# A change to a kernel

A Trainium2 kernel in raw Bass for eight cores. Each change is traced through the code before it is run; then its result is given, and at the end why.

## The inputs

From the reference program:

~~~python
kernel_name = 'mk_seq_postln_d1_jaxref_1024_9dcb24'
def setup_inputs(seed: int = 0):
    np.random.seed(seed)
    _w = jnp.asarray
    def _L0_attn_setup():
        import jax, jax.numpy as jnp
        import numpy as np
        B, S, D = (4, 2048, 1024)
        key = jax.random.key(seed)
        k1, k2 = jax.random.split(key)
        x = jax.random.normal(k1, (B, S, D), dtype=jnp.float32)
        W = jax.random.normal(k2, (2 * D, D), dtype=jnp.float32) * 0.02
        return {'x': x, 'W': W}
    _L0_attn_in = _L0_attn_setup()
    def _L0_ffn_setup():
        import jax, jax.numpy as jnp
        import numpy as np
        DIM = 1024
        def _reference_tuple_inner(x, W_r, W_k, W_v, mu_r, mu_k):
            B, T, C = x.shape
            x_prev = jnp.concatenate([jnp.zeros((B, 1, C), x.dtype), x[:, :-1, :]], axis=1)
            xr = mu_r * x + (1.0 - mu_r) * x_prev
            xk = mu_k * x + (1.0 - mu_k) * x_prev
            r = jax.nn.sigmoid(jnp.einsum('btc,dc->btd', xr, W_r))
            k = jnp.einsum('btc,dc->btd', xk, W_k)
            k_act = jnp.square(jax.nn.relu(k))
            out = r * jnp.einsum('btc,dc->btd', k_act, W_v)
            new_state = x[:, -1, :]
            return (out, new_state)
        key = jax.random.key(seed)
        ks = jax.random.split(key, 6)
        B, T, C = (8, 2048, DIM)
        x = jax.random.normal(ks[0], (B, T, C), dtype=jnp.float32)
        s = 1.0 / np.sqrt(C)
        W_r = jax.random.uniform(ks[1], (C, C), jnp.float32, -s, s)
        W_k = jax.random.uniform(ks[2], (C, C), jnp.float32, -s, s)
        W_v = jax.random.uniform(ks[3], (C, C), jnp.float32, -s, s)
        mu_r = jax.random.uniform(ks[4], (C,), jnp.float32)
        mu_k = jax.random.uniform(ks[5], (C,), jnp.float32)
        return {'x': x, 'W_r': W_r, 'W_k': W_k, 'W_v': W_v, 'mu_r': mu_r, 'mu_k': mu_k}
    _L0_ffn_in = _L0_ffn_setup()
    _d = {
        "L0_attn_x": _L0_attn_in["x"],
        "L0_attn_W": _L0_attn_in["W"],
        "L0_ffn_W_r": _L0_ffn_in["W_r"],
        "L0_ffn_W_k": _L0_ffn_in["W_k"],
        "L0_ffn_W_v": _L0_ffn_in["W_v"],
        "L0_ffn_mu_r": _L0_ffn_in["mu_r"],
        "L0_ffn_mu_k": _L0_ffn_in["mu_k"],
    }
    _x0 = _d["L0_attn_x"]
    _d["L0_attn_x"] = jax.random.normal(jax.random.fold_in(jax.random.key(seed), 1), (8, 2048, 1024), dtype=_x0.dtype)
    del _x0
    return _d
~~~

## The kernel

This version passes the check below. Parts that the changes do not touch are left out, as marked.

~~~python
import contextlib
import itertools
import numpy as np
import concourse.bass as bass
import concourse.mybir as mybir
from concourse.bass_utils import run_bass_kernel_spmd
F32 = mybir.dt.float32
BF16 = mybir.dt.bfloat16
AF = mybir.ActivationFunctionType
ALU = mybir.AluOpType
AX = mybir.AxisListType
S, D = 2048, 1024
# ... lines 13 to 16 left out
KB = 1024
# ... lines 18 to 22 left out
POS = {q: p for p, q in enumerate(ORDER)}
def build_program():
    nc = bass.Bass("TRN2", target_bir_lowering=False)
    def din(name, shape):
        return nc.dram_tensor(name, shape, F32, kind="ExternalInput").ap()
# ... lines 28 to 33 left out
    y_d = nc.dram_tensor("y", [S, D], F32, kind="ExternalOutput").ap()
    x1_d = nc.dram_tensor("x1", [S, D], F32, kind="Internal").ap()
    x1t_d = nc.dram_tensor("x1t", [D, S + 128], F32, kind="Internal").ap()
    wc_d = nc.dram_tensor("wc", [3, 2, 7, 512, 512], BF16, kind="Internal").ap()
    ka_d = nc.dram_tensor("ka", [D, S], F32, kind="Internal").ap()
    r_d = nc.dram_tensor("r", [S, D], F32, kind="Internal").ap()
    q_d = nc.dram_tensor("q", [D, S], F32, kind="Internal").ap()
    s0_d = nc.dram_tensor("s0", [128, 8192], BF16, kind="Internal").ap()
    vs_d = nc.dram_tensor("vs", [2, 2, 128, 4096], BF16, kind="Internal").ap()
# ... lines 43 to 48 left out
    oA, oB, oC, oD, oE, oF, oG = 0, 32 * KB, 64 * KB, 96 * KB, 128 * KB, 160 * KB, 176 * KB
    oST = 192 * KB
    oX = oST + NST * STG_B + 16
    oM = oX + 4 * KB
    XT = [hilo("XT0", 8, 512, oA), hilo("XT1", 8, 512, oB), hilo("XT2", 8, 512, oC), hilo("XT3", 8, 512, oE)]
    V = [hilo("V0", 4, 1024, oA + 16 * KB), hilo("V1", 4, 1024, oB + 16 * KB),
         hilo("V2", 4, 1024, oC + 16 * KB), hilo("V3", 4, 1024, oF)]
    XQ = [hilo("XQ0", 8, 512, oE + 16 * KB), hilo("XQ1", 8, 512, oE),
          hilo("XQ2", 8, 512, oE + 16 * KB), hilo("XQ3", 8, 512, oG)]
    STA = at("STA", [128, NST * 516], F32, oST)
    STG = [STA[:, i * 516:i * 516 + 513] for i in range(NST)]
    FOUR = [STA.rearrange("p (s w) -> p s w", w=516)[:, 0:4, 0:512],
            at("STB", [128, 2048], F32, oB + 16 * KB).rearrange("p (s w) -> p s w", w=512)]
    XS1 = at("XS1", [128, 4096], F32, oE + 16 * KB).rearrange("p (s w) -> p s w", w=512)
    def slots(name, offs):
        return [at(f"{name}{m}", [128, 4096], BF16, o).rearrange("p (h c w) -> p h c w", h=2, w=512)
                for m, o in enumerate(offs)]
    WQ = [[at(f"WQ{i}{n}", [128, 1024], BF16, (oD + i * 4 * KB if i < 6 else oB + i * 4 * KB) + e * 2 * KB)
           for e, n in enumerate("HL")] for i in range(NCH)]
    def two(name, off):
        return at(name, [128, 8192], BF16, off).rearrange("p (m h c w) -> p m h c w", m=2, h=2, w=512)
    WY01, WY36, WY45 = two("WY01", oF), two("WY36", oE + 16 * KB), two("WY45", oC + 16 * KB)
    WY = [WY01[:, 0], WY01[:, 1], slots("WY2", [oD + 24 * KB])[0], WY36[:, 0], WY45[:, 0], WY45[:, 1], WY36[:, 1]]
    WKS = [at(f"WKS{n}", [128, 512], F32, (oC, oE)[n // 8] + n % 8 * 2 * KB) for n in range(16)]
    SBF = [at(f"SBF{e}", [128, 8192], BF16, o) for e, o in enumerate([oD, oG])]
    SB = [[tuple(b[:, p * 2048 + h * 1024:p * 2048 + (h + 1) * 1024].rearrange("p (m w) -> p m w", w=256)
                 for h in range(2)) for p in range(4)] for b in SBF]
    QSN = [at(f"QSN{i}", [128, 512], F32, oD + 16 * KB + i * 2 * KB) for i in range(3)]
    QOUT = [at(f"QOUT{i}", [128, 512], F32, o) for i, o in enumerate([oD + 22 * KB, oX, oX + 2 * KB])]
    QFIRST = [at(f"QFIRST{i}", [128, 512], F32, oE + i * 2 * KB) for i in range(8)]
    HL = [at(f"HL{i}", [128, 1024], BF16, oB + 24 * KB + i * 2 * KB).rearrange("p (h w) -> p h w", w=512)
          for i in range(4)]
    WS = [at(f"WS{i}", [128, 2048], F32, oG + i * 8 * KB).rearrange("p (s w) -> p s w", w=512) for i in range(2)]
    PROB = at("PROB", [128, 2048], F32, oD)
    PROBS = at("PROBS", [128, 512], F32, oD + 28 * KB)
    PH = [at(f"PH{i}", [128, 1024], BF16, o) for i, o in enumerate([oD + 24 * KB, oD + 26 * KB, oST + 4 * STG_B])]
    PT = [at(f"PT{i}", [128, 1024], BF16, o)
          for i, o in enumerate([oD + 8 * KB, oD + 10 * KB, oD + 30 * KB, oX, oX + 2 * KB])]
    Z = [at(f"Z{i}", [128, 1024], F32, oD + 12 * KB + i * 4 * KB) for i in range(2)]
    XTS = [at(f"XTS{i}", [128, 512], F32, oD + 20 * KB + i * 2 * KB) for i in range(2)]
    def several(name, n, w, off):
        return at(name, [128, n * w], BF16, off).rearrange("p (m w) -> p m w", w=w)
# ... lines 91 to 104 stand in the diff
    AC = [[(seven(f"AC{b}{p}H", 256, o), seven(f"AC{b}{p}L", 256, o + 3584)) for p, o in enumerate(offs)]
          for b, offs in enumerate([[oD + 24 * KB, oC + 8 * KB, oC + 15 * KB, oC + 22 * KB],
                                    [oE, oE + 7 * KB, oB + 8 * KB, oB + 15 * KB]])]
    TP = [at(f"TP{i}", [128, 1024], F32, o) for i, o in enumerate([oD + 4 * KB, oB, oB + 4 * KB, oD + 16 * KB])]
    SU = [at(f"SU{i}", [128, 1024], F32, o) for i, o in enumerate([oX, oD])]
    SN = [at(f"SN{i}", [128, 512], F32, o) for i, o in enumerate([oE + 14 * KB, oC + 29 * KB, oD + 4 * KB])]
    OUT = [at(f"OUT{i}", [128, 512], F32, o) for i, o in enumerate([oD + 6 * KB, oB + 22 * KB, oST + 4 * STG_B])]
    RR = [at(f"RR{i}", [128, 1024], F32, oA + o * KB) for i, o in enumerate([0, 4, 24, 28, 8, 12])]
    X1 = [at(f"X1_{i}", [128, 1024], F32, o)
          for i, o in enumerate([oA + 16 * KB, oA + 20 * KB, oB + 24 * KB, oB + 28 * KB, oD + 8 * KB, oD + 12 * KB])]
# ... lines 115 to 136 left out
    ZERO = at("ZERO", [128, 512], F32, oC + 24 * KB)
    PS = [nc.alloc_psum_tensor(f"ps{i}", [128, 512], F32).ap() for i in range(8)]
    stack = contextlib.ExitStack()
    def sem(name):
        return stack.enter_context(nc.semaphore(name))
    ld_c = sem("ld_c")
    ld_x0 = [sem(f"ld_x0{i}") for i in range(2)]
    ld_h = [sem(f"ld_h{i}") for i in range(2)]
    ld_f = [sem(f"ld_f{i}") for i in range(2)]
    ld_st = [sem(f"ld_st{i}") for i in range(NST)]
# ... lines 147 to 157 stand in the diff
    ld_pt = [sem(f"ld_pt{i}") for i in range(5)]
    st_o = [sem(f"st_o{i}") for i in range(3)]
    ld_r, ld_x1, st_y = ([sem(f"{n}{i}") for i in range(NROW)] for n in ("ld_r", "ld_x1", "st_y"))
    pe_p, pe_s, pe_t, pe_pv = sem("pe_p"), sem("pe_s"), sem("pe_t"), sem("pe_pv")
    pe_m = {m: sem(f"pe_m{m}") for m in range(1, 8)}
    pe_v = sem("pe_v")
    v_step, v_st, v_p, v_pt = sem("v_step"), sem("v_st"), sem("v_p"), sem("v_pt")
    v_negm, v_z, v_var, v_x1 = sem("v_negm"), sem("v_z"), sem("v_var"), sem("v_x1")
    v_wp, v_ts, v_w, v_mx, v_ac = sem("v_wp"), sem("v_ts"), sem("v_w"), sem("v_mx"), sem("v_ac")
    v_k, v_x, v_xs, v_sl = sem("v_k"), sem("v_x"), sem("v_xs"), sem("v_sl")
    vv = sem("vv")
    a_k, a_x, a_t, a_s, a_q, av_u1 = sem("a_k"), sem("a_x"), sem("a_t"), sem("a_s"), sem("a_q"), sem("av_u1")
    v_c = {k: sem(f"v_c{k}") for k in (11, 22, 21, 12)}
    v_u = {k: sem(f"v_u{k}") for k in (2, 3, 4)}
    v_last = sem("v_last")
    v_rm, v_y, v_init = sem("v_rm"), sem("v_y"), sem("v_init")
    a_st, a_p, a_pt, a_exp, a_xt = sem("a_st"), sem("a_p"), sem("a_pt"), sem("a_exp"), sem("a_xt")
    a_w, a_mx, a_ac, a_u1, a_y = sem("a_w"), sem("a_mx"), sem("a_ac"), sem("a_u1"), sem("a_y")
    a_re, a_ka, a_sig = sem("a_re"), sem("a_ka"), sem("a_sig")
    a_sm, a_nm, a_sq = sem("a_sm"), sem("a_nm"), sem("a_sq")
    g_rs, g_nb, g_s, g_add = sem("g_rs"), sem("g_nb"), sem("g_s"), sem("g_add")
    g_step = sem("g_step")
# ... lines 180 to 182 left out
    CH = []
    N = {}
    def add(name, items):
        N[name] = (len(CH), len(CH) + len(items))
# ... lines 187 to 191 left out
    def mixed(x):
        tt, p = 3 - x % 16 // 4, x % 4
        add(f"m{x}", [("m", x1t_d[c * 128:(c + 1) * 128, tt * 512 + 127:tt * 512 + 640], 2 * x + e)
                      for e, c in enumerate((p + 4, p))])
# ... lines 196 to 198 left out
    add("xq1a", [xs(q_d, 1, cc, XQ[1]) for cc in range(4)])
    add("xq1b", [xs(q_d, 1, cc, XQ[1]) for cc in range(4, 8)])
    for x in range(32):
        mixed(x)
    def ring_place(n):
        return n % NST if n < N["m0"][0] else (n - N["m0"][0]) % 4
    PLACE, NTH, OLD, last, times = [], [], [], {}, {}
    for n in range(len(CH)):
        i = ring_place(n)
        PLACE.append(i)
        OLD.append(last.get(i))
        last[i] = n
        times[i] = times.get(i, 0) + 1
        NTH.append(times[i])
    def landed(wait, n):
        wait(ld_st[PLACE[n]], 16 * NTH[n])
    n_plain = list(itertools.accumulate(1 if c[0] == "st" else 0 for c in CH))
    def plain(n):
# ... lines 217 to 232 stand in the diff
        return FOURS.index([f for f in FOURS if f[0:3] == (kind, a, half)][0])
    def four_landed(wait, n):
        wait(ld_f[FOURS[n][3]], 64 * NTH4[n])
    def pieces(k):
        kind, u = WU[k]
        if kind == "u" and u >= EARLY:
            return WS[u % 2]
        return FOUR[FOURS[four(kind, u)][3]]
    def x_at(t, p, kind="x"):
        if t == 1 and kind == "x":
            return XS1[:, p * 2:p * 2 + 2, :]
        n = four(kind, t, p // 2)
# ... lines 245 to 247 left out
    SORDER = [(0, "x"), (3, "x"), (2, "s"), (1, "s")]
    def s_unit(i):
        t, kind = SORDER[i // 4]
        return t, i % 4, kind
# ... lines 252 to 256 left out
    def plain_parts(k):
        kind, p = WU[k]
        if kind == "wv":
            return [((0, 2), WY01[:, :, 0, p, :], WY01[:, :, 1, p, :]),
                    ((2, 3), WY[2][:, 0, p, :], WY[2][:, 1, p, :])]
        h, l = UO_P[uo_at(p)]
        return [((0, 3), h, l)]
    def sums_parts(k):
        kind, p = WU[k]
        if kind == "wv":
            return [((0, 2), WY36[:, :, 0, p, :], WY36[:, :, 1, p, :]),
                    ((2, 4), WY45[:, :, 0, p, :], WY45[:, :, 1, p, :])]
        h, l = UO_T[uo_at(p)]
        return [((0, 4), h, l)]
    def span(src, ab):
        return src[:, ab[0], :] if ab[1] - ab[0] == 1 else src[:, ab[0]:ab[1], :]
    WPOS = (0, 1, 2, 3, 5, 6, 4)
# ... lines 274 to 314 left out
    def q_out(n):
        return QFIRST[n] if n < 8 else QOUT[1 + n % 2]
    def G(q):
        return q // 4 + 1
    def first(q):
        return sum(G(p) for p in ORDER[:POS[q]])
# ... lines 321 to 324 left out
    def after(q):
        return ORDER[POS[q] + 1] if POS[q] < 15 else None
# ... lines 327 to 340 left out
    def there(q, g):
# ... lines 342 to 344 left out
        while p is not None and (G(p) <= g or (p > 3) != (q > 3)):
# ... lines 346 to 348 left out
    for k in range(40):
        i = k % 5 if k < first(7) else k % 2
        j = k % 2 if k < first(7) else 2
        PTI.append(i)
        OLDPT.append(lastt.get(i))
        NPT.append(1 if OLDPT[k] is None else NPT[OLDPT[k]] + 1)
        PHI.append(j)
        OLDPH.append(lasth.get(j))
# ... lines 357 to 383 left out
        elif k in (6, 7, 5):
# ... lines 385 to 397 left out
    def pair_free(wait, x):
# ... lines 399 to 404 left out
        elif x >= 4:
            wait(pe_s, 40)
        elif x > 0:
            wait(v_ac, 2 * x)
        else:
            wait(v_pt, first(8) + 3)
    def sync_program(sy):
        def load_pieces(u):
            if u < EARLY + 2:
                sy.wait_ge(pe_s, first(12) + 4)
            else:
                sy.wait_ge(v_w, ku(u) - 1)
            for k, d in enumerate(unit_of(u)):
                sy.dma_start(out=WS[u % 2][:, k, :], in_=d).then_inc(ld_u[u % 2], 16)
        def load(n):
            if OLD[n] is not None:
# ... lines 421 to 425 left out
            elif PLACE[n] == 0:
                sy.wait_ge(v_w, ku(6) + 1)
            dst = STG[PLACE[n]] if CH[n][0] == "m" else STG[PLACE[n]][:, 0:512]
            sy.dma_start(out=dst, in_=CH[n][1]).then_inc(ld_st[PLACE[n]], 16)
        def loads(name, a=0, b=None):
            n0, n1 = N[name]
            for n in range(n0 + a, n1 if b is None else n0 + b):
# ... lines 433 to 438 left out
        def load_four(n):
            kind, i, half, q = FOURS[n]
            if n > 1:
                kind0, i0, half0, _ = FOURS[OLD4[n]]
                if kind0 == "x" and i0 == 2:
                    sy.wait_ge(v_x, x_done(i0, 2 * half0 + 1))
                elif kind0 in ("x", "s"):
                    sy.wait_ge(v_sl, s_done(i0, half0))
                else:
                    sy.wait_ge(v_w, WU.index((kind0, i0)) + 1)
            if kind in ("x", "s"):
                src = [x_rows(i, c) for p in (2 * half, 2 * half + 1) for c in (p, p + 4)]
            elif kind == "wv":
                src = quarters(wv_d, i)
            else:
                src = unit_of(i)
            for k, d in enumerate(src):
                sy.dma_start(out=FOUR[q][:, k, :], in_=d).then_inc(ld_f[q], 16)
        def load_v(t):
            for h in range(2):
                dst = V[t][h].rearrange("p c w -> p (c w)")
                sy.dma_start(out=dst, in_=vs_d[t - 2, h, :, :]).then_inc(ld_v[t - 2], 16)
        def load_half(s, m, h, done):
            src = wc_d[s, h, WPOS[m], :, :].rearrange("(c p) w -> p c w", p=128)
            sy.dma_start(out=W[s][m][:, h], in_=src).then_inc(done, 16)
        def load_slot(s, m, done):
            for h in range(2):
                load_half(s, m, h, done)
        def load_unit(x):
            if x < 32:
                for n in range(*N[f"m{x}"]):
# ... lines 470 to 474 left out
            for e, c in enumerate((p + 4, p)):
                sy.dma_start(out=tp(x)[:, e * 512:(e + 1) * 512],
                             in_=ka_d[c * 128:(c + 1) * 128, t0:t0 + 512]).then_inc(ld_t[tp_at(x) - 1], 16)
        def store_out(o):
            b, (i, j, u) = o // 8, QUARTERS[o % 8]
            t0 = tokens(2 * b) + i * 256
            if b < 4:
                sy.wait_ge(a_ka, o + 1)
                r0 = j * 512 + u * 256
                dst = ka_d[r0:r0 + 256, t0:t0 + 256].rearrange("(t p) s -> p t s", p=128)
                sy.dma_start(out=dst, in_=OUT[o % 3].rearrange("p (t s) -> p t s", s=256)).then_inc(st_o[o % 3], 16)
            else:
                sy.wait_ge(a_sig, o - 32 + 1)
                dst = r_d[t0 + u * 128:t0 + u * 128 + 128, j * 512:(j + 1) * 512]
                sy.dma_start(out=dst, in_=OUT[o % 3]).then_inc(st_o[o % 3], 16)
# ... lines 490 to 511 left out
        for i, cc in enumerate(CC):
            sy.dma_start(out=FOUR[i // 4][:, i % 4, :], in_=x_rows(0, cc)).then_inc(ld_x0[i] if i < 2 else ld_k[i + 1], 16)
            load_k(2 * i)
            load_k(2 * i + 1)
        for p in range(4):
            for e in range(2):
                sy.dma_start(out=XS1[:, 2 * p + e, :], in_=x_rows(1, p + 4 * e)).then_inc(ld_h[p // 2], 16)
        sy.dma_start(out=IDN, in_=ident_d).then_inc(ld_c, 16)
        sy.dma_start(out=MASK, in_=mask_d).then_inc(ld_c, 16)
        sy.dma_start(out=MUR, in_=mur_d).then_inc(ld_c, 16)
# ... lines 522 to 534 stand in the diff
            sy.wait_ge(st_v[i], 64)
        sy.wait_ge(pe_v, v_made(7, 7))
        load_v(2)
        sy.wait_ge(pe_v, v_made(7, 2))
        load_v(3)
        loads("xq0", 5)
        loads("xq2", 0, 5)
        def turn(q, g):
            k, w = first(q) + g, wid(q, g)
            sy.wait_ge(v_pt, k + 1)
            if OLDPT[k] is not None:
                sy.wait_ge(pe_pv, OLDPT[k] + 1)
            sy.dma_start_transpose(out=PT[PTI[k]][:, 0:2 * w].rearrange("p (c s) -> p c s", s=128),
                                   in_=PH[PHI[k]][:, 0:2 * w]).then_inc(ld_pt[PTI[k]], 16)
        for q in ORDER:
            for g in range(G(q)):
                turn(q, g)
            if q in UNIT_A and UNIT_A[q] + 2 < 12:
                load_pieces(UNIT_A[q] + 2)
# ... lines 554 to 565 stand in the diff
                    sy.wait_ge(st_xt[i], 16 * (POS[11] + 1))
                sy.wait_ge(st_zero, 32)
                load_unit(0)
                load_unit(1)
            elif q == 8:
                load_slot(0, 0, ld_w[0])
                load_slot(0, 4, ld_w[0])
            elif q == 7:
                load_unit(2)
# ... lines 575 to 582 stand in the diff
                    sy.wait_ge(st_xt[i], 16 * (POS[7] + 1))
                load_unit(4)
                load_slot(0, 3, ld_wm)
            elif q == LAST:
                load_slot(0, 6, ld_wg)
                load_slot(0, 2, ld_wg)
        for x in (5, 6, 7):
            load_unit(x)
        for b in range(12):
            s = b // 4
            for u in range(2):
# ... lines 594 to 603 left out
                def store(k):
                    store_out(8 * b + k)
                    if k in (0, 2, 3, 5, 6) and b % 4 < 3:
                        i = 5 * (b % 4) + (0, 2, 3, 5, 6).index(k)
                        if i == 0 and b == 0:
                            sy.wait_ge(pe_pv, 40)
                            sy.wait_ge(pe_s, 40)
# ... lines 611 to 651 left out
    def gpsimd_program(gp):
        done = [0]
        def step(ins):
            ins.then_inc(g_step, 1)
            done[0] += 1
            gp.wait_ge(g_step, done[0])
        def load_z(q):
            gp.dma_start(out=Z[POS[q] % 2], in_=xtok_d[q * 128:(q + 1) * 128, :]).then_inc(ld_z[POS[q] % 2], 16)
        def rstd(m):
            if 16 <= m < 31:
                gp.wait_ge(a_sq, m - 15)
                if m >= 18:
                    gp.wait_ge(a_y, m - 17)
                step(gp.tensor_scalar(VE[m % 2], SQ[m % 2], 1.0 / D, EPS, op0=ALU.mult, op1=ALU.add))
            else:
                gp.wait_ge(v_var, m + 1 if m < 16 else 17)
            gp.tensor_tensor(RS[m % 2], VE[m % 2], NEGH, op=ALU.pow).then_inc(g_rs, 1)
            if 16 <= m < 31:
                gp.wait_ge(g_rs, m + 1)
                gp.tensor_tensor(NB[m % 2], NM[m % 2], RS[m % 2], op=ALU.mult).then_inc(g_nb, 1)
        def sums(x):
            if x < 32:
                gp.wait_ge(v_mx, 2 * x + 2)
            else:
                keys_landed(gp.wait_ge, x)
            if x < 5:
                if x > 0:
                    gp.wait_ge(v_ac, 2 * x)
                else:
                    gp.wait_ge(pe_pv, max(k for k in range(first(7)) if PTI[k] > 2) + 1)
            elif x == 5:
                gp.wait_ge(v_pt, 40)
            else:
                gp.wait_ge(v_ac, 2 * (x - 1))
            a12, a22, a11, a21 = (tp(x)[:, k * 256:(k + 1) * 256] for k in range(4))
            s1, s2, s3, s4 = (su(x)[:, k * 256:(k + 1) * 256] for k in range(4))
            step(gp.tensor_tensor(s1, a21, a22, op=ALU.add))
            gp.tensor_tensor(s3, a11, a21, op=ALU.subtract)
            step(gp.tensor_tensor(s2, s1, a11, op=ALU.subtract))
            gp.tensor_tensor(s4, a12, s2, op=ALU.subtract).then_inc(g_s, 1)
        adds = [0]
        def residual(b, k):
            i, j, u = QUARTERS[k]
            g = 4 * (b - 8) + 2 * u + 1 - i
            c = slice(j * 512, (j + 1) * 512)
            gp.wait_ge(ld_x1[g % NROW], 16 * (g // NROW + 1))
            adds[0] += 1
            gp.wait_ge(v_rm, adds[0])
            gp.tensor_tensor(X1[g % NROW][:, c], X1[g % NROW][:, c], RR[g % NROW][:, c], op=ALU.add).then_inc(g_add, 1)
        def wc_at(u, h, a, b):
            p = u % 4
            return wc_d[u // 4, h, a:b, p * 128:(p + 1) * 128, :].rearrange("m p w -> p m w")
# ... lines 704 to 714 stand in the diff
            gp.dma_start(out=s0_d[:, c], in_=SBF[1][:, c]).then_inc(st_s0, 16)
        gp.wait_ge(v_init, 1)
        for i in range(2):
# ... lines 718 to 723 stand in the diff
            store_plain(u)
            store_sums(u)
        gp.wait_ge(pe_v, v_made(7, 3))
        load_z(ORDER[0])
        gp.wait_ge(v_p, 32)
        load_z(ORDER[1])
        for m, q in enumerate(ORDER):
            x = MIXES[after(q)] if after(q) in MIXES else None
# ... lines 732 to 735 left out
            gp.wait_ge(v_x1, m + 1)
            gp.dma_start(out=x1_d[q * 128:(q + 1) * 128, :], in_=Z[m % 2]).then_inc(st_x1[m % 2], 16)
            for i in range(2):
                gp.wait_ge(a_xt, 2 * m + i + 1)
                dst = x1t_d[i * 512:(i + 1) * 512, (q + 1) * 128:(q + 2) * 128].rearrange("(c p) s -> p c s", p=128)
                gp.dma_start(out=dst, in_=XTS[i].rearrange("p (c s) -> p c s", s=128)).then_inc(st_xt[i], 16)
            if m < 14:
                gp.wait_ge(st_x1[m % 2], 16 * (m // 2 + 1))
# ... lines 744 to 749 stand in the diff
            b, k, y = 8 + t // 2, 4 * (t % 2), 36 + 2 * t
            if y + 1 < 48:
                sums(y + 1)
            residual(b, k)
            if t > 0:
                rstd(2 * t + 14)
                rstd(2 * t + 15)
            residual(b, k + 1)
# ... lines 758 to 764 left out
    def tensor_program(te):
# ... lines 766 to 788 left out
        for i, cc in enumerate(CC):
# ... lines 790 to 799 left out
        for t in range(1, 4):
            x = XT[t]
            for j in range(8):
                te.wait_ge(a_q, 8 * (t - 1) + j + 1)
                for i, cc in enumerate(CC):
# ... lines 805 to 808 left out
        def product_v(v, k):
# ... lines 810 to 822 left out
            elif v == 0 and k == 6:
                te.wait_ge(v_w, WU.index(("wv", 3)) + 1)
# ... lines 825 to 839 left out
        def scores(blocks):
            for q, g in blocks:
                if (q, g) in ((15, 0), (11, 0), (7, 0), (3, 0)):
                    staged(N[{15: "xq3", 11: "xq2", 7: "xq1b", 3: "xq0"}[q]][1] - 1)
# ... lines 844 to 846 left out
                if p is not None:
                    te.wait_ge(a_exp, first(p) + g + 1)
# ... lines 849 to 855 left out
                mm.then_inc(pe_s, 1)
        def flip_x(q, i):
# ... lines 858 to 863 left out
            elif q == 3 and i == 0:
                te.wait_ge(a_exp, first(2) + 1)
            elif q == 14:
                te.wait_ge(a_exp, first(1 - i) + 1)
# ... lines 868 to 913 left out
        for q in ORDER:
# ... lines 915 to 934 left out
            for g in range(n):
# ... lines 936 to 943 left out
                turned(te.wait_ge, first(q) + g)
                pt = PT[PTI[first(q) + g]]
# ... lines 946 to 968 left out
    def vector_program(ve):
        done = [0]
        def step(ins):
            ins.then_inc(v_step, 1)
            done[0] += 1
            ve.wait_ge(v_step, done[0])
# ... lines 975 to 993 left out
        def t_sums(k):
# ... lines 995 to 999 left out
            done[0] += 2
            ve.wait_ge(v_step, done[0])
            step(ve.tensor_tensor(b22, b22, b11, op=ALU.subtract))
            ve.tensor_tensor(b21, b21, b22, op=ALU.subtract).then_inc(v_ts, 1)
        def low_sums(k):
# ... lines 1005 to 1007 left out
            ins.then_inc(v_w, 1)
# ... lines 1009 to 1015 left out
        def s_sums(i):
            t, p, kind = s_unit(i)
            x = x_at(t, p, kind)
            if kind == "x":
                ve.wait_ge(v_x, x_done(t, p))
            else:
                four_landed(ve.wait_ge, four(kind, t, p // 2))
            a11, a21, a12, a22 = x[:, 0, 0:256], x[:, 0, 256:512], x[:, 1, 0:256], x[:, 1, 256:512]
            ve.tensor_tensor(a22, a21, a22, op=ALU.add).then_inc(v_step, 1)
            ve.tensor_tensor(a21, a11, a21, op=ALU.subtract).then_inc(v_step, 1)
            done[0] += 2
            ve.wait_ge(v_step, done[0])
            step(ve.tensor_tensor(a11, a22, a11, op=ALU.subtract))
            ve.tensor_tensor(a12, a12, a11, op=ALU.subtract).then_inc(v_xs, 1)
        def low_s(i):
            hi, lo = s_into(i)
            ve.wait_ge(a_s, i + 1)
            minus(lo.rearrange("p (e m) w -> p e (m w)", e=2), hi.rearrange("p (e m) w -> p e (m w)", e=2),
                  x_at(*s_unit(i))).then_inc(v_sl, 1)
# ... lines 1035 to 1039 left out
            if v > 0:
                ve.wait_ge(vv, v_summed(v - 1, 12))
            add_v(QSN[1], QSN[0], vbank(v, 6), vv)
        def vu3(v):
            ve.wait_ge(pe_v, v_made(v, 7))
            ve.wait_ge(vv, v_summed(v, "u2"))
            add_v(QSN[2], QSN[1], vbank(v, 7), vv)
        def v_sum(v, c):
# ... lines 1048 to 1054 stand in the diff
            ve.wait_ge(vv, v_summed(v, "u3"))
            add_v(QOUT[o], QSN[1 if c == 12 else 2], vbank(v, k), vv)
        def low_v(v, c):
            m = 4 * v + TIMES_V.index(c)
            hi, lo = v_into(m)
            ve.wait_ge(a_p, m + 1)
            minus(lo, hi, vbank(v, 2) if c == 11 else QOUT[(22, 21, 12).index(c)]).then_inc(v_p, 1)
        ve.memset(ZERO, 0.0).then_inc(v_init, 1)
        ve.memset(NEGH, -0.5)
        ve.memset(CONST0.ap(), 0.0).then_inc(v_init, 1)
        for i in range(8):
# ... lines 1066 to 1068 left out
            if i in (4, 6):
                low_s(i // 2 - 2)
            if i in (2, 4, 6):
                s_sums(i // 2 - 1)
        def weights(k):
            low_plain(k)
            t_sums(k)
            low_sums(k)
        low_x(1, 0)
        low_x(1, 1)
        low_s(2)
        s_sums(3)
        low_x(1, 2)
        low_x(1, 3)
        low_s(3)
        for p in range(4):
            low_x(2, p)
        for k in range(3):
            weights(k)
        for half in range(2):
            low_x(3, 2 * half)
            low_x(3, 2 * half + 1)
            s_sums(4 + 2 * half)
# ... lines 1092 to 1129 stand in the diff
            if v == 6:
                low_st(*half_of("xq3", 4, 8))
            v_sum(v, 21)
            low_v(v, 21)
            v_sum(v, 12)
        low_v(7, 12)
        low_st(*N["xq0"])
        def row_max(q, g):
            w = wid(q, g)
            ve.wait_ge(pe_s, first(q) + g + 1)
# ... lines 1140 to 1145 left out
        def low_p_t(q, g):
            k, w = first(q) + g, wid(q, g)
# ... lines 1148 to 1150 left out
        def inv_sum(q):
            ve.wait_ge(a_exp, first(q) + G(q))
# ... lines 1153 to 1155 left out
        def variance(m, src, eps):
            for h in range(2):
                st = ve.bn_stats(BN[:, 6 * h:6 * h + 6], src[:, h * 512:(h + 1) * 512])
# ... lines 1159 to 1165 left out
        def attn_rows(q):
            m = POS[q]
            ve.wait_ge(ld_z[m % 2], 16 * (m // 2 + 1))
            ve.wait_ge(pe_pv, first(q) + G(q))
# ... lines 1170 to 1177 left out
        def mix(x):
            mu1 = MUK1 if x < 16 else MUR1
            for e, n in enumerate(range(*N[f"m{x}"])):
# ... lines 1181 to 1202 left out
        for q in ORDER:
            prev, nxt = before(q), after(q)
            early = nxt is not None and nxt not in ended(SCORES[q])
            if prev is not None:
# ... lines 1207 to 1209 left out
            for i, (c, g) in enumerate(SCORES[q]):
                row_max(c, g)
                if i == 0:
                    low_probs(q, 2, 4)
                    if prev is not None:
# ... lines 1215 to 1219 left out
                    if q in UNIT_A:
                        low_plain(ku(UNIT_A[q]))
                        t_sums(ku(UNIT_A[q]))
                if i == 1 and q in UNIT_A:
                    low_sums(ku(UNIT_A[q]))
# ... lines 1225 to 1232 left out
            if nxt is not None and not early:
                low_probs(nxt, 0, at_once(nxt))
            if q in CASTS:
                low_st(*CASTS[q])
            if q in MIXES:
                mix(MIXES[q])
            if nxt is not None:
# ... lines 1240 to 1340 left out
    def scalar_program(sc):
# ... lines 1342 to 1344 left out
                sc.copy(CH[n][2], STG[PLACE[n]][:, 0:512]).then_inc(a_st, 1)
        def flat(t, a, b):
            return t[:, a:b, :].rearrange("p m w -> p (m w)")
        def high_k(n):
            i, h = n // 2, n % 2
            sc.wait_ge(ld_k[k_sem(n)], 16 if n < 2 else 32 if n < 4 else 48)
            sc.copy(WQ[i][0][:, h * 512:(h + 1) * 512], WKS[n]).then_inc(a_k, 1)
# ... lines 1352 to 1357 stand in the diff
            if kind == "u" and u >= EARLY:
                sc.wait_ge(ld_u[u % 2], 64 * ((u - EARLY) // 2 + 1))
            else:
                four_landed(sc.wait_ge, four(kind, u))
            for ab, hi, lo in plain_parts(k):
                ins = sc.copy(hi, span(pieces(k), ab))
            ins.then_inc(a_w, 1)
        def high_t(k):
            kind, u = WU[k]
# ... lines 1367 to 1370 left out
            elif kind == "u" and nth_there(u) > 1:
                sc.wait_ge(st_wt[uo_at(u)], 32 * (nth_there(u) - 1))
# ... lines 1373 to 1380 left out
                sc.wait_ge(ld_k[i + 1], 48)
            sc.copy(XT[0][0][:, CC[i], :], FOUR[i // 4][:, i % 4, :]).then_inc(a_x, 1)
        def high_x(t, p):
            if t == 1:
                sc.wait_ge(ld_h[p // 2], 64)
            else:
                four_landed(sc.wait_ge, four("x", t, p // 2))
# ... lines 1388 to 1395 stand in the diff
            if i == 4:
                sc.wait_ge(st_s0, 64)
            elif i == 8:
                sc.wait_ge(pe_p, 32)
            elif i == 12:
                sc.wait_ge(pe_v, v_made(1, 3))
            sc.wait_ge(v_xs, i + 1)
            hi = s_into(i)[0].rearrange("p (e m) w -> p e (m w)", e=2)
            sc.copy(hi, x_at(*s_unit(i))).then_inc(a_s, 1)
# ... lines 1405 to 1417 stand in the diff
                if n > a:
                    q_store(n - 1)
            q_store(b - 1)
        def copy_vu1(v):
            sc.wait_ge(pe_v, v_made(v, 1))
            if v > 0:
                sc.wait_ge(vv, v_summed(v - 1, "u2"))
            sc.copy(QSN[0], vbank(v, 1)).then_inc(av_u1, 1)
        def high_v(v, c):
# ... lines 1427 to 1435 left out
            elif m == 24:
                sc.wait_ge(st_wp[0], 32 * EARLY)
                sc.wait_ge(st_wt[0], 32 * EARLY)
            if c == 11:
                sc.wait_ge(pe_v, v_made(v, 2))
                src = vbank(v, 2)
            else:
                sc.wait_ge(vv, v_summed(v, c))
                src = QOUT[(22, 21, 12).index(c)]
            sc.copy(v_into(m)[0], src).then_inc(a_p, 1)
        def spill(m):
# ... lines 1447 to 1451 left out
            dst = vs_d[v_block(v) - 2, :, :, c0:c0 + 512].rearrange("h p w -> p h w")
            sc.dma_start(out=dst, in_=HL[m % 4]).then_inc(st_v[m % 4], 16)
        sc.wait_ge(v_init, 2)
        sc.copy(SM[0], NEGH)
        for i in range(8):
            high_x0(i)
            high_k(2 * i)
            high_k(2 * i + 1)
            if i in (3, 5):
                high_s(i // 2 - 1)
        high_x(1, 0)
        high_x(1, 1)
        high_s(2)
# ... lines 1465 to 1522 stand in the diff
            high_v(v, 11)
            spill(4 * v)
            if v == 6:
                high_st(*half_of("xq3", 4, 8))
            high_v(v, 21)
            spill(4 * v + 1)
        high_v(7, 12)
        sc.wait_ge(pe_v, v_made(7, 4))
        high_st(*N["xq0"])
        def expo(q, g):
# ... lines 1533 to 1536 left out
            if p is not None:
                sc.wait_ge(v_pt, first(p) + g + 1)
            sc.activation(out=prob(q, g), in_=place(q, g), func=AF.Exp, bias=NEGM[POS[q] % 3], scale=1.0,
                          accum_out=Z4[POS[q] % 3][:, g:g + 1]).then_inc(a_exp, 1)
        def high_p_t(q, g):
            k, w = first(q) + g, wid(q, g)
            sc.wait_ge(a_exp, k + 1)
            if OLDPH[k] is not None:
                turned(sc.wait_ge, OLDPH[k])
            if k == first(7):
                sc.wait_ge(v_st, plain(N["xq1b"][1] - 1))
# ... lines 1548 to 1553 left out
        def scale(x):
            mu = MUK if x < 16 else MUR
            pair_free(sc.wait_ge, x)
            for e, n in enumerate(range(*N[f"m{x}"])):
# ... lines 1558 to 1561 left out
        def high_pieces(x):
            b, p = x // 4, x % 4
            if x == 0:
                turned(sc.wait_ge, first(7) - 1)
                turned(sc.wait_ge, first(7) - 2)
            elif x == 1:
                sc.wait_ge(pe_pv, first(8) + 3)
            elif x == 4:
                sc.wait_ge(pe_s, 40)
# ... lines 1571 to 1587 left out
            for g in range(a, min(b, G(q))):
                high_p_t(q, g)
        def softmax(blocks, nxt):
            chunks = ended(blocks)
            if nxt is not None and nxt not in chunks:
                high_probs(nxt, 0, 2)
            for c in chunks:
                for g in range(G(c)):
# ... lines 1596 to 1608 stand in the diff
            high_probs(q, 2, 4)
            if q in UNIT_A:
                high_plain(ku(UNIT_A[q]))
            if prev in MIXES:
                high_sums(MIXES[prev])
            if q == 3:
                rows_t(15, 0)
            elif q in (13, 0, 12):
                for i in range(2):
                    rows_t({13: 14, 0: 13, 12: 1}[q], i)
# ... lines 1619 to 1626 stand in the diff
            if q in MIXES:
                scale(MIXES[q])
            if G(q) > 1 and q < 15:
                rows_t(prev, 0)
                rows_t(prev, 1)
            elif q == 3:
# ... lines 1633 to 1638 stand in the diff
                high_probs(after(q), at_once(after(q)), 2)
            if q in MIXES:
                high_pieces(MIXES[q])
        scale(4)
        scale(5)
        def copy_u1(n):
            sc.wait_ge(pe_m[1], n + 1)
            if n > 0:
# ... lines 1647 to 1738 left out
~~~

## The check

Each version is built for the chip and then run in the instruction-level simulator with its race detector on. The run must end, and the outputs must be finite and agree with the reference within bounds. A version can fail by a data race, a semaphore race, a deadlock, NaN or inf, wrong values, a read of memory that it has not written, or a refusal by the build. The simulator fills memory that was never written with NaN and refuses most reads of bytes that still belong to an earlier tile.

## Change 1, to the kernel above

~~~diff
--- before.py
+++ after.py
@@ -91,14 +91,14 @@
     def seven(name, w, off):
         return several(name, 7, w, off)
     UO_P = [[several(f"UOP{i}{h}", 3, 512, o + e * 3 * KB) for e, h in enumerate("HL")]
-            for i, o in enumerate([oA + 16 * KB, oF])]
+            for i, o in enumerate([oA + 16 * KB, oE, oF])]
     UO_T = [[several(f"UOT{i}{h}", 4, 512, o + 6 * KB + e * 4 * KB) for e, h in enumerate("HL")]
-            for i, o in enumerate([oA + 16 * KB, oF])]
+            for i, o in enumerate([oA + 16 * KB, oE, oF])]
     EARLY = 7
     def uo_at(u):
-        return 0 if u < EARLY else 1
+        return 0 if u < EARLY else 1 if u == EARLY else 2
     def nth_there(u):
-        return u + 1 if u < EARLY else u - EARLY + 1
+        return u + 1 if u < EARLY else 1 if u == EARLY else u - EARLY
     WA = slots("WA", [oE + 16 * KB, oE + 24 * KB, oG + 8 * KB, oF + 8 * KB, oC, oF, oG])
     WB = slots("WB", [oA, oA + 8 * KB, oD + 16 * KB, oA + 24 * KB, oA + 16 * KB, oB + 24 * KB, oD + 8 * KB])
     W = [WA, WB, WA]
@@ -147,11 +147,11 @@
     ld_k = [sem(f"ld_k{i}") for i in range(9)]
     ld_v, ld_u = ([sem(f"{n}{i}") for i in range(2)] for n in ("ld_v", "ld_u"))
     ld_s0, st_s0 = sem("ld_s0"), sem("st_s0")
-    st_q = [sem(f"st_q{i}") for i in range(2)]
+    st_q, st_r = sem("st_q"), [sem(f"st_r{i}") for i in range(2)]
     st_v = [sem(f"st_v{i}") for i in range(4)]
     ld_z, st_x1, st_xt = ([sem(f"{n}{i}") for i in range(2)] for n in ("ld_z", "st_x1", "st_xt"))
     st_zero = sem("st_zero")
-    st_wp, st_wt = ([sem(f"{n}{i}") for i in range(2)] for n in ("st_wp", "st_wt"))
+    st_wp, st_wt = ([sem(f"{n}{i}") for i in range(3)] for n in ("st_wp", "st_wt"))
     ld_w = [sem(f"ld_w{i}") for i in range(3)]
     ld_wg, ld_wm = sem("ld_wg"), sem("ld_wm")
     ld_t = [sem(f"ld_t{i}") for i in range(3)]
@@ -217,16 +217,17 @@
         return n_plain[n]
     def half_of(name, a, b):
         return N[name][0] + a, N[name][0] + b
-    CASTS = {12: N["xq1a"], 11: N["xq1b"]}
+    CASTS = {11: N["xq1a"], 10: N["xq1b"]}
     MIXES = {ORDER[11 + x]: x for x in range(4)}
     FOURS = [("x", 0, 0, 0), ("x", 0, 1, 1), ("x", 2, 0, 0), ("x", 2, 1, 1), ("wv", 0, 0, 0), ("wv", 1, 0, 1),
              ("wv", 2, 0, 0), ("x", 3, 0, 1), ("x", 3, 1, 0), ("wv", 3, 0, 1), ("u", 0, 0, 0), ("u", 1, 0, 1),
-             ("u", 2, 0, 0), ("u", 3, 0, 1), ("s", 2, 0, 0), ("s", 2, 1, 1), ("u", 4, 0, 0), ("s", 1, 0, 1),
-             ("s", 1, 1, 0), ("u", 5, 0, 0), ("u", 6, 0, 0)]
+             ("s", 2, 0, 0), ("s", 2, 1, 1), ("u", 2, 0, 0), ("u", 3, 0, 1), ("s", 1, 0, 0), ("s", 1, 1, 1),
+             ("u", 4, 0, 0), ("u", 5, 0, 0), ("u", 6, 0, 0)]
     OLD4 = [max((m for m in range(n) if FOURS[m][3] == FOURS[n][3]), default=None) for n in range(len(FOURS))]
     NTH4 = [sum(1 for m in range(2, n + 1) if FOURS[m][3] == FOURS[n][3]) for n in range(len(FOURS))]
     WU = [f[0:2] for f in FOURS if f[0] in ("wv", "u")] + [("u", u) for u in range(EARLY, 12)]
-    UNIT_A = {11: 7, 10: 8, 9: 9, 8: 10, 7: 11}
+    UNIT_A = {12: 7, 11: 8, 10: 9, 9: 10, 8: 11}
+    UNIT_V = {0: 2, 1: 3, 3: 4, 4: 5, 5: 6}
     def ku(u):
         return WU.index(("u", u))
     def four(kind, a, half=0):
@@ -522,13 +523,14 @@
         sy.dma_start(out=MUK, in_=muk_d).then_inc(ld_c, 16)
         for n in range(2, 19):
             load_four(n)
-        load_four(19)
         sy.wait_ge(st_s0, 64)
         sy.wait_ge(pe_v, v_made(3, 3))
         sy.dma_start(out=SBF[0], in_=s0_d).then_inc(ld_s0, 16)
+        load_four(19)
         load_four(20)
+        sy.wait_ge(st_q, 128)
         for i in range(2):
-            sy.wait_ge(st_q[i], 16 * 16)
+            sy.wait_ge(st_r[i], 16 * 12)
         loads("xq3")
         loads("xq0", 0, 5)
         for i in range(4):
@@ -554,12 +556,12 @@
             if q == 13:
                 loads("xq2", 5)
             elif q == 0:
+                load_pieces(EARLY)
+                load_pieces(EARLY + 1)
+            elif q == 12:
                 loads("xq1a")
                 loads("xq1b", 0, 1)
-            elif q == 12:
-                load_pieces(EARLY)
-                load_pieces(EARLY + 1)
-            elif q == 11:
+            elif q == 10:
                 loads("xq1b", 1)
             elif q == 9:
                 for i in range(2):
@@ -575,8 +577,8 @@
                 load_slot(0, 1, ld_w[0])
             elif q == 6:
                 load_unit(3)
-                sy.wait_ge(st_wp[1], 32 * nth_there(11))
-                sy.wait_ge(st_wt[1], 32 * nth_there(11))
+                sy.wait_ge(st_wp[2], 32 * nth_there(11))
+                sy.wait_ge(st_wt[2], 32 * nth_there(11))
                 load_slot(0, 5, ld_wm)
             elif q == 5:
                 for i in range(2):
@@ -704,11 +706,11 @@
         def store_plain(u):
             gp.wait_ge(v_wp, ku(u) + 1)
             for h in range(2):
-                gp.dma_start(out=wc_at(u, h, 0, 3), in_=UO_P[0][h]).then_inc(st_wp[0], 16)
+                gp.dma_start(out=wc_at(u, h, 0, 3), in_=UO_P[uo_at(u)][h]).then_inc(st_wp[uo_at(u)], 16)
         def store_sums(u):
             gp.wait_ge(v_w, ku(u) + 1)
             for h in range(2):
-                gp.dma_start(out=wc_at(u, h, 3, 7), in_=UO_T[0][h]).then_inc(st_wt[0], 16)
+                gp.dma_start(out=wc_at(u, h, 3, 7), in_=UO_T[uo_at(u)][h]).then_inc(st_wt[uo_at(u)], 16)
         def store_s0(p):
             gp.wait_ge(v_sl, p + 1)
             c = slice(p * 2048, (p + 1) * 2048)
@@ -718,6 +720,7 @@
             dst = x1t_d[i * 512:(i + 1) * 512, 0:128].rearrange("(c p) s -> p c s", p=128)
             gp.dma_start(out=dst, in_=ZERO.rearrange("p (c s) -> p c s", s=128)).then_inc(st_zero, 16)
         gp.wait_ge(v_init, 2)
+        gp.wait_ge(v_w, 1)
         for p in range(4):
             store_s0(p)
         for u in range(EARLY):
@@ -744,6 +747,9 @@
                 load_z(ORDER[m + 2])
             if x is not None:
                 sums(x)
+            if after(q) in UNIT_A:
+                store_plain(UNIT_A[after(q)])
+                store_sums(UNIT_A[after(q)])
         for x in range(6, 37):
             sums(x)
         for t in range(8):
@@ -1048,7 +1054,7 @@
             k = {22: 5, 21: 4, 12: 3}[c]
             o = (22, 21, 12).index(c)
             if v == 0 and o > 0:
-                ve.wait_ge(st_q[o - 1], 16 * 16)
+                ve.wait_ge(st_r[o - 1], 16 * 12)
             elif v > 0:
                 ve.wait_ge(v_p, 4 * (v - 1) + TIMES_V.index(c) + 1)
             ve.wait_ge(pe_v, v_made(v, k))
@@ -1092,38 +1098,39 @@
             s_sums(5 + 2 * half)
             low_s(4 + 2 * half)
             low_s(5 + 2 * half)
-        for k in range(3, 8):
+        for k in range(3, 6):
             weights(k)
         for i in range(8, 12):
             s_sums(i)
         for v in range(8):
-            k = {1: ku(4), 4: ku(5), 5: ku(6)}.get(v)
-            i = {2: 12, 3: 14}.get(v)
+            k = ku(UNIT_V[v]) if v in UNIT_V else None
             if v > 0:
                 low_v(v - 1, 12)
             else:
-                low_s(8)
-                low_s(9)
+                for i in range(8, 12):
+                    low_s(i)
+            if v == 2:
+                s_sums(12)
+                s_sums(13)
             if k is not None:
                 low_plain(k)
-            if i is not None:
-                s_sums(i)
-                s_sums(i + 1)
             vu2(v)
+            if v == 2:
+                low_s(12)
+                low_s(13)
             if k is not None:
                 t_sums(k)
-            if i is not None:
-                low_s(i)
             vu3(v)
             v_sum(v, 22)
-            if i is not None:
-                low_s(i + 1)
+            if v == 2:
+                s_sums(14)
+                s_sums(15)
             low_v(v, 22)
             if k is not None:
                 low_sums(k)
-            if v == 0:
-                low_s(10)
-                low_s(11)
+            if v == 2:
+                low_s(14)
+                low_s(15)
             elif v == 6:
                 low_st(*half_of("xq3", 0, 4))
             low_v(v, 11)
@@ -1352,6 +1359,8 @@
         def high_plain(k):
             kind, u = WU[k]
             if kind == "u" and u == EARLY:
+                sc.wait_ge(pe_s, first(12) + 4)
+            elif kind == "u" and u == EARLY + 1:
                 sc.wait_ge(pe_pv, first(12) + 4)
             elif kind == "u" and nth_there(u) > 1:
                 sc.wait_ge(st_wp[uo_at(u)], 32 * (nth_there(u) - 1))
@@ -1388,8 +1397,7 @@
             if t == 2 and p == 0:
                 sc.wait_ge(v_k, 16)
             elif t == 3 and p == 0:
-                for e in range(2):
-                    sc.wait_ge(st_q[e], 64)
+                sc.wait_ge(st_q, 128)
             hi = XT[t][0].rearrange("p (e c) w -> p e c w", e=2)[:, :, p, :]
             sc.copy(hi, x_at(t, p)).then_inc(a_x, 1)
         def high_s(i):
@@ -1405,13 +1413,13 @@
         def q_evict(n):
             sc.wait_ge(pe_p, n + 1)
             if n >= 10:
-                sc.wait_ge(st_q[n % 2], 16 * (n // 2))
+                sc.wait_ge(st_r[n % 2], 16 * (n // 2 - 4))
             sc.copy(q_out(n), PS[n % 8]).then_inc(a_q, 1)
         def q_store(n):
             sc.wait_ge(a_q, n + 1)
             t, j = n // 8, n % 8
             dst = q_d[j * 128:(j + 1) * 128, t * 512:(t + 1) * 512]
-            sc.dma_start(out=dst, in_=q_out(n)).then_inc(st_q[n % 2], 16)
+            sc.dma_start(out=dst, in_=q_out(n)).then_inc(st_q if n < 8 else st_r[n % 2], 16)
         def q_tiles(a, b):
             for n in range(a, b):
                 q_evict(n)
@@ -1465,58 +1473,57 @@
         high_x(1, 2)
         high_x(1, 3)
         high_s(3)
-        q_tiles(0, 8)
+        for n in range(8):
+            q_evict(n)
         for p in range(4):
             high_x(2, p)
-        def weights(k):
+        def weights(k, a, b, c):
             high_plain(k)
+            q_tiles(a, b)
             high_t(k)
-        weights(0)
-        q_tiles(8, 10)
-        weights(1)
-        q_tiles(10, 13)
-        weights(2)
-        q_tiles(13, 15)
+            q_tiles(b, c)
+        weights(0, 8, 9, 10)
+        for n in range(4):
+            q_store(n)
+        weights(1, 10, 11, 12)
+        for n in range(4, 8):
+            q_store(n)
+        weights(2, 12, 13, 14)
         high_x(3, 0)
         high_x(3, 1)
         high_s(4)
+        q_tiles(14, 15)
         high_s(5)
+        q_tiles(15, 16)
         high_x(3, 2)
         high_x(3, 3)
         high_s(6)
+        q_tiles(16, 17)
         high_s(7)
-        q_tiles(15, 17)
-        weights(3)
-        q_tiles(17, 19)
-        weights(4)
-        q_tiles(19, 21)
-        weights(5)
-        q_tiles(21, 23)
-        weights(6)
-        q_tiles(23, 25)
-        weights(7)
-        q_tiles(25, 32)
+        weights(3, 17, 18, 19)
+        weights(4, 19, 20, 21)
+        weights(5, 21, 23, 24)
+        q_tiles(24, 32)
         for v in range(8):
-            k = {1: ku(4), 4: ku(5), 5: ku(6)}.get(v)
-            i = {2: 12, 3: 14}.get(v)
+            k = ku(UNIT_V[v]) if v in UNIT_V else None
             if v > 0:
                 high_v(v - 1, 12)
                 spill(4 * v - 2)
             else:
-                high_s(8)
-                high_s(9)
+                for i in range(8, 12):
+                    high_s(i)
             copy_vu1(v)
+            if v == 2:
+                high_s(12)
+                high_s(13)
             if k is not None:
                 high_plain(k)
                 high_t(k)
-            if i is not None:
-                high_s(i)
-                high_s(i + 1)
             spill(4 * v - 1)
             high_v(v, 22)
-            if v == 0:
-                high_s(10)
-                high_s(11)
+            if v == 2:
+                high_s(14)
+                high_s(15)
             elif v == 6:
                 sc.wait_ge(pe_v, v_made(5, 3))
                 high_st(*half_of("xq3", 0, 4))
@@ -1596,13 +1603,6 @@
                     expo(c, g)
                     if c == nxt and g == min(1, G(c) - 1):
                         high_probs(c, 0, at_once(c))
-        def store_unit(u):
-            sc.wait_ge(v_w, ku(u) + 1)
-            p = u % 4
-            for h in range(2):
-                for a, b, src, done in ((0, 3, UO_P, st_wp), (3, 7, UO_T, st_wt)):
-                    dst = wc_d[u // 4, h, a:b, p * 128:(p + 1) * 128, :].rearrange("m p w -> p m w")
-                    sc.dma_start(out=dst, in_=src[1][h]).then_inc(done[1], 16)
         softmax(FIRST, 15)
         for q in ORDER:
             prev = before(q)
@@ -1619,8 +1619,6 @@
             if q in UNIT_A:
                 high_t(ku(UNIT_A[q]))
             softmax(SCORES[q], after(q))
-            if q in UNIT_A:
-                store_unit(UNIT_A[q])
             if q == 13:
                 sc.wait_ge(pe_s, first(0) + 1)
                 high_st(*N["xq2"])
@@ -1633,6 +1631,9 @@
                 rows_t(15, 1)
             if q == 12:
                 sc.wait_ge(pe_s, first(12) + 4)
+            if q == 11:
+                sc.wait_ge(st_wp[1], 32)
+                sc.wait_ge(st_wt[1], 32)
             if q in CASTS:
                 high_st(*CASTS[q])
             if q != LAST:
~~~

### Trace

1. Hunks in order.
   - `UO_P`/`UO_T` gain a third place: oA+16K, oE, oF. `uo_at` and `nth_there` follow.
   - `st_q` becomes one semaphore plus `st_r[2]`; `st_wp`/`st_wt` grow to three each.
   - `CASTS` moves from 12/11 to 11/10. `FOURS` is reordered. `UNIT_A` starts at 12. `UNIT_V` is new.
   - Sync: `load_four(19)` moves after the `s0_d` reload; `st_q`/`st_r` waits change; `load_pieces(7)`, `(8)` move to q==0, xq1a to q==12, the rest of xq1b to q==10.
   - GpSimd: indexed stores, a `v_w` 1 wait, and the stores of units 7..11.
   - Vector and Scalar: a new interleave of weights, q tiles and S units; `store_unit` goes; waits are added at q==11.

2. ORDER is not printed. The `rows_t` special cases, `POS[11]`, `first` and the total of 40 fit 15,3,14,2,13,1,0,12,11,10,9,8,7,6,5,4. Then first(12)=16, first(11)=20, first(8)=29, first(7)=32.

3. Q tiles. Does the renumbering keep slots safe? Tiles 0..7 go to `QFIRST`, with eight stores on `st_q`, total 128. `high_x(3, 0)` overwrites oE (XT3) after `st_q` 128, and stores 0..3 and 4..7 are issued after `weights(0)` and `weights(1)`, ahead of it on the same queue. Evict 10 waits `st_r[0]` 16*(5-4)=16, which is store 8. Evict 12 waits 32, stores 8 and 10. Evict 31 waits `st_r[1]` 176, the eleven odd stores 9..29. The pieces 8-9, 9-10, 10-11, ..., 21-23, 23-24, 24-32 cover 8..31 once. Each parity has 12 stores, matching 16*12 in `v_sum` and on sync. Each wait asks for every increment issued so far on its semaphore, so partial DMA counts cannot meet it; the Trainium skill says only the full 16 means landed. This closes.

4. `FOURS` by hand. Loads 12 and 13 (s2) replace u0 and u1, waiting `v_w` 5 and 6; Vector now does `weights(3..5)`, then `s_sums(8..11)`. Load 14 (u2) replaces s20 and waits `v_sl` through unit 9; load 15 (u3) waits through unit 11. Both come from the four `low_s` at the head of v=0, before `low_plain(u2)`. Load 16 (s10) waits `v_w` 7 from v=0, and 17 (s11) waits 8 from v=1; both are used at v=2. Load 18 (u4) waits for units 12 and 13, done at v=2, and is used at v=3.
   Could the later `load_four(19)` starve v=4? Sync first needs `v_made(3,3)`. Scalar at v=4 reaches `high_plain(u5)` only after `copy_vu1(4)` has seen `v_made(4,1)`. Product 3 of v=3 therefore precedes u5, and u4 was loaded earlier. No cycle.

5. The handshake at v=2. Vector runs `s_sums(12)`, `s_sums(13)`, `vu2`, `low_s(12)`, `low_s(13)`, `vu3`, `v_sum 22`, `s_sums(14)`, `s_sums(15)`, `low_v 22`, `low_s(14)`, `low_s(15)`. Scalar runs `copy_vu1`, `high_s(12)`, `high_s(13)`, spill, `high_v 22`, `high_s(14)`, `high_s(15)`. Each wait points to something earlier on the other engine. FOUR[1] lies in V1's space and now ends with s11. Spills and blocks put V1's first write at v=4, where `high_v` follows a Vector sum issued after `low_s(15)`. Closed.

6. GpSimd's `gp.wait_ge(v_w, 1)`: could `high_s(4)`'s `st_s0` 64 wait in a circle? wv0 finishes in `weights(0)` on both engines, before `high_s(4)`. It needs no S0 store. Closed.

7. Unit 7 in oE. XT3 serves the scores of group 3, the last being (12,3). `high_plain` waits `pe_s` 20. `softmax(SCORES[q], after(q))` requires the next q's exponentials to have run, so this wait at q==12 is already satisfiable. Vector writes the low parts after Scalar's highs. XQ1 overwrites oE at q==11 behind `st_wp[1]` 32 and `st_wt[1]` 32, matching one unit with two stores on each. Vector's low cast ordering after `a_st` is in left-out lines; XQ1's hi/lo pattern is unchanged.

8. Sync at q==0 waits `pe_s` 20 before issuing turn(12). PV of 12 needs its exponentials, which need all four score blocks, so the scores cannot wait on that turn. WS at oG replaces XQ3, whose last reads are the same scores. Unit 7 waits `ld_u[1]` 64, unit 8 `ld_u[0]` 64, unit 9 `ld_u[1]` 128. `load_pieces(9)` waits `v_w` 12, since ku(u)=4+u makes that unit 7 finished.

9. Stores in the GpSimd loop. In iteration 0 it waits `v_w` 12, produced in Vector's iteration 12, after GpSimd has given row 0's rstd. The next rstd, for row 12, is needed only in Vector's iteration 11. Unit 8 is stored in iteration 12, unit 9 in 11, unit 10 in 10. Scalar's unit 11 waits 96 on place 2, namely units 8, 9 and 10. Unit 11 is stored in iteration 9 after `sums(0)`, which needs `v_mx` 2 and `pe_pv` 30; neither needs that store. Sync at q==6 waits 32*4=128, right for four units. Place 2 over V3 waits `pe_pv` 20 for unit 8. Reads of unit 7 from `wc_d` are ordered through Scalar's q==11 wait, then `a_pt`, `v_pt` and sync's turns.

10. Are the later casts late for consumers? xq1a at 11 and xq1b at 10 feed (7,0). `SCORES` is left out; a score of 7 inside `SCORES[10]` would hang. Row 7 is three rows ahead of 10, and the printed code shows nothing that places it there. Vector's `low_sums` at i==1 also needs two entries in `SCORES[12]`. Block 11 alone has three, but the list is not printed. `high_p_t` at k=32 still waits for xq1b before using PH[2]'s ring slot. Xq1b's loads follow `load_pieces(11)`, waiting `v_w` 14, completed in Vector's iteration 10 before its cast.

11. Weighing. Every count agrees: 128, 12 per parity, 224 on place 0, 32 on place 1, 128 on place 2. The riskiest new access is unit 7 written over XT3 and then replaced by XQ1. `sc.wait_ge(pe_s, first(12) + 4)` closes the front and the q==11 waits on `st_wp[1]` and `st_wt[1]` close the back. What remains is possible: a hang through the unprinted `SCORES`. The forecast is that the version passes.

Verdict before the run: it passes the check (chance of passing: 80 in 100).

### Result

The version passed the check. It also gave the right result on a Trainium2 chip.

## Why change 1 passed

A near version failed with a data race:

~~~text
RaceCondition: Single-core race (core 0)
WRITE(XQ1H_61) without proper synchronization with prior op READ(UOP1H_144) that updates st_wp1 to 16, but this WRITE only waited on st_wp1 >= 0. The prior op is SDMA packets on SWDGE queue 0 (qPoolDynamic) engines 0,1,2,3,4,5,6,7,8,9,10,11,12,13,14,15 (#64 on engine 0).
Prior Instruction I-1223 :  PL DMACopy out=[dt.bfloat16@wc_set+3866624:[[512, 128], [262144, 3], [1, 512]]] in=[dt.bfloat16@UOP1H_144_set:[[1536, 128], [512, 3], [1, 512]]] queue=qPoolDynamic mode=Copy oob_is_err=True cce_op=AluOpType.bypass single_packet=False ant_dge_precooked=False  update:S[st_wp1]+=16
[cut]
~~~

From that version to this one:

~~~diff
--- before.py
+++ after.py
@@ -1632,4 +1632,7 @@
             if q == 12:
                 sc.wait_ge(pe_s, first(12) + 4)
+            if q == 11:
+                sc.wait_ge(st_wp[1], 32)
+                sc.wait_ge(st_wt[1], 32)
             if q in CASTS:
                 high_st(*CASTS[q])
~~~

The change gives unit 7 a third pair of places at oE, where XT3 lived, and XQ1 (hi/lo at oE) takes that space over afterwards. The weak point is the back edge. The stores of unit 7 now leave on the GpSimd queue, reading `UO_P[1]` and `UO_T[1]`, while Scalar's `high_st(*CASTS[q])` for q == 11 starts writing XQ1 into the same space.

`sc.wait_ge(st_wp[1], 32)` and `sc.wait_ge(st_wt[1], 32)` under `if q == 11:` close it. Place 1 serves one unit, each array has two stores of 16, so 32 is every increment on each semaphore. The Trainium skill's DMA page says data has landed only once the full increment has arrived.

The near version differs only in lacking these three lines. Its message names exactly this pair: a WRITE to `XQ1H_61` against the READ of `UOP1H_144` by `I-1223`, a Pool DMA that "updates st_wp1 to 16", where the write "only waited on st_wp1 >= 0". The `st_wt` half is not named in the printed message; without its wait it likely races too.

The front edge is held by `sc.wait_ge(pe_s, first(12) + 4)` in `high_plain`, which puts the last block-12 scores before the overwrite.

The trace in hindsight. Step 7 decided it: it named the overwrite of oE by XQ1 and the two waits of 32, the very lines the near version lacks. Step 10 is loose in one place: the first of xq1b's four loads is issued at q == 12 by `loads("xq1b", 0, 1)`, and only the other three follow `load_pieces(11)`. Recounted: 8 first stores give 128, 12 per parity afterwards; place 2 takes units 8 to 11, so 32*4=128. Step 2 inferred ORDER, and steps 7 and 10 leaned on left-out lines for Vector's low cast and for `SCORES`. The pass settles the doubt about a hang through `SCORES` for this build and, as the chip result was also right, for that chip run.

To carry over. When a staging buffer moves to space that a later buffer takes over, and its stores are issued from another engine, check that the new writer is ordered behind the completion of every store reading that space, as the two waits for 32 do here.
